# A change to a kernel

A Trainium2 kernel in raw Bass. Each change is traced through the code before it is run; then its result is given, and at the end why.

## The inputs

From the reference program:

~~~python
kernel_name = 'mk_gnn_ffn_d4_gnn_r32_e10b88'
~~~

The reference program's inputs, by name, type and shape:

~~~text
x: float32 [3125, 256]
src: int32 [53125]
dst: int32 [53125]
edge_attr_8: float32 [53125, 8]
edge_weight: float32 [53125]
L0_gnn_W: float32 [4, 256, 64]
L0_gnn_a_src: float32 [4, 64, 1]
L0_gnn_a_dst: float32 [4, 64, 1]
L0_ffn_router_w: float32 [8, 256]
L0_ffn_w1: float32 [8, 256, 256]
L0_ffn_b1: float32 [8, 256]
L0_ffn_w2: float32 [8, 256, 256]
L0_ffn_b2: float32 [8, 256]
L1_gnn_W_rel: float32 [256, 256]
L1_gnn_b_rel: float32 [256]
L1_gnn_W_root: float32 [256, 256]
L1_gnn_gamma: float32 [256]
L1_gnn_beta: float32 [256]
L1_ffn_W1: float32 [256, 1024]
L1_ffn_b1: float32 [1024]
L1_ffn_Wg: float32 [1024, 8]
L1_ffn_bg: float32 [8]
L1_ffn_Wd: float32 [8, 1024, 256]
L1_ffn_bd: float32 [8, 256]
L2_gnn_W1: float32 [256, 256]
L2_gnn_as1: float32 [256]
L2_gnn_ad1: float32 [256]
L2_gnn_b1: float32 [256]
L2_gnn_W2: float32 [256, 256]
L2_gnn_as2: float32 [256]
L2_gnn_ad2: float32 [256]
L2_gnn_b2: float32 [256]
L2_gnn_W3: float32 [256, 256]
L2_gnn_as3: float32 [256]
L2_gnn_ad3: float32 [256]
L2_gnn_b3: float32 [256]
L2_ffn_Wr: float32 [256, 8]
L2_ffn_br: float32 [8]
L2_ffn_ln_g: float32 [8, 256]
L2_ffn_ln_b: float32 [8, 256]
L2_ffn_W1: float32 [8, 256, 1024]
L2_ffn_b1: float32 [8, 1024]
L2_ffn_W2: float32 [8, 1024, 256]
L2_ffn_b2: float32 [8, 256]
L3_gnn_c1_w1: float32 [256, 256]
L3_gnn_c1_b1: float32 [256]
L3_gnn_c1_w2: float32 [256, 256]
L3_gnn_c1_b2: float32 [256]
L3_gnn_c1_g: float32 [256]
L3_gnn_c1_b: float32 [256]
L3_gnn_bn1_g: float32 [256]
L3_gnn_bn1_b: float32 [256]
L3_gnn_c2_w1: float32 [256, 256]
L3_gnn_c2_b1: float32 [256]
L3_gnn_c2_w2: float32 [256, 256]
L3_gnn_c2_b2: float32 [256]
L3_gnn_c2_g: float32 [256]
L3_gnn_c2_b: float32 [256]
L3_gnn_bn2_g: float32 [256]
L3_gnn_bn2_b: float32 [256]
L3_ffn_Wr: float32 [256, 8]
L3_ffn_br: float32 [8]
L3_ffn_W1: float32 [8, 256, 512]
L3_ffn_b1: float32 [8, 512]
L3_ffn_W2: float32 [8, 512, 256]
L3_ffn_b2: float32 [8, 256]
L3_ffn_gamma: float32 [256]
L3_ffn_beta: float32 [256]
~~~

## The kernel

This version passes the check below. Parts that the changes do not touch are left out, as marked.

~~~python
from contextlib import ExitStack
import concourse.bass as bass
from concourse import mybir
F32 = mybir.dt.float32
BF16 = mybir.dt.bfloat16
I32 = mybir.dt.int32
I16 = mybir.dt.int16
U16 = mybir.dt.uint16
ALU = mybir.AluOpType
ACT = mybir.ActivationFunctionType
AX_X = mybir.AxisListType.X
RMAX = bass.bass_isa.ReduceOp.max
N, E, C = 3125, 53125, 256
P = 125
T = N // P
CH = E // P
KH = C // 128
GT = 5
# ... lines 19 to 21 left out
SPAN_T = 2
SPANS_N = -(-T // SPAN_T)
R_CH = CH // T
ROUNDS = CH // R_CH
WIN = 160
assert ROUNDS * R_CH == CH
U = 18
UC = 3
PAD = max(U, R_CH)
BIG = 1.0e30
# ... lines 32 to 34 left out
NX = 8
HEADS = 4
HO = C // HEADS
LN_EPS = 1e-5
class Phase:
    count = 0
# ... lines 41 to 49 left out
    def __exit__(self, *args):
        done = self.stack.__exit__(*args)
# ... lines 52 to 54 left out
    def sb(self, name, shape, dt=F32):
        return self.stack.enter_context(self.nc.sbuf_tensor(self.tag + name, shape, dt))
    def psum(self, name, shape, dt=F32):
        return self.stack.enter_context(self.nc.psum_tensor(self.tag + name, shape, dt))
    def sem(self, name):
        self.sems.append(self.nc.alloc_semaphore(self.tag + name))
        return self.sems[-1]
    def block(self):
        return self.stack.enter_context(self.nc.Block())
class Steps:
    def __init__(self, eng, sem, base=0):
        self.eng, self.sem, self.base, self.n = eng, sem, base, 0
    def __call__(self, ins):
        self.n += 1
        ins.then_inc(self.sem, 1)
        self.eng.wait_ge(self.sem, self.base + self.n)
# ... lines 71 to 76 left out
class Graph:
    def __init__(self, nc, stack):
        def sb(name, shape, dt=F32):
            return stack.enter_context(nc.sbuf_tensor(name, shape, dt))
        self.src = sb("src_col", [P, CH + PAD], I32)
        self.dst = sb("dst_col", [P, CH + PAD], I32)
        self.dstf = sb("dst_value", [P, CH + PAD])
        self.weight = sb("edge_weight_col", [P, CH + PAD])
        self.iota = sb("node_number", [P, N + WIN], I16)
# ... lines 86 to 90 left out
    def rounds_of(self, eng, j, spans=True):
        own = self.range[0:1, int(spans)]
        most = -(-CH // (U if spans else UC))
        rounds = eng.value_load(own[:, 1, tile(j)], min_val=1, max_val=most)
        before = eng.value_load(own[:, 2, tile(j)], min_val=0, max_val=most * T)
# ... lines 96 to 102 left out
        count = eng.value_load(self.windows[0:1, 1, tile(r)], min_val=1, max_val=most)
        before = eng.value_load(self.windows[0:1, 2, tile(r)], min_val=0, max_val=most * ROUNDS)
        return first, count, before
def window_at(nc, first, w):
    at = nc.s_assert_within(first + w * WIN, 0, N - 1, skip_runtime_bounds_check_because="a round's last window starts at or before its last destination")
# ... lines 108 to 110 left out
def load_graph(nc, g, src, dst, weight, x, X):
    with Phase(nc) as ph:
# ... lines 113 to 121 left out
        scratch = ph.sb("scratch", [T, CH])
# ... lines 123 to 131 left out
        made = ph.sem("made")
        counted = ph.sem("counted")
        step = ph.sem("step")
# ... lines 135 to 138 left out
        block = ph.block()
        @block.sync
        def _(sp):
            sp.wait_ge(cleared, 4)
            sp.dma_start(g.dst[:, 0:CH], dst).then_inc(loaded, 16)
            sp.dma_start(g.src[:, 0:CH], src).then_inc(loaded, 16)
            sp.dma_start(g.weight[:, 0:CH], weight).then_inc(loaded, 16)
            sp.dma_start(X[:], rows(x)).then_inc(x_loaded, 16)
            sp.wait_ge(x_loaded, 16)
        @block.gpsimd
        def _(pool):
            pool.memset(g.ident[:], 0.0).then_inc(made, 1)
            pool.wait_ge(made, 1)
            pool.affine_select(out=g.ident[:], in_=g.ident[:], compare_op=ALU.not_equal, fill=1.0, base=0,
                               pattern=[[-1, 128]], channel_multiplier=1).then_inc(made, 1)
# ... lines 154 to 160 left out
        def _(pe):
            pe.wait_ge(made, 2)
            pe.wait_ge(reached, 1)
            for h in range(2):
                last = pe.transpose(turned[:, h, 0:T], reach[:, h:h + 1], g.ident[0:T, 0:T])
            last.then_inc(reach_turned, 1)
        @block.vector
        def _(dve):
# ... lines 169 to 211 left out
            for m, (n, u) in enumerate(((T, UC), (SPANS_N, U))):
                own = g.range[0:1, m]
# ... lines 214 to 242 left out
    then(dve.scalar_tensor_tensor(out=var[:], in0=diff[:], scalar=0.25, in1=var[:], op0=ALU.mult, op1=ALU.add))
# ... lines 244 to 248 left out
def normalize(nc, g, X, XT, XN=None, unit_rows=False, twice=False, table=None):
    with Phase(nc) as ph:
# ... lines 251 to 262 left out
        step = ph.sem("step")
# ... lines 264 to 268 left out
        kept = ph.sem("kept")
        stored = ph.sem("stored")
        block = ph.block()
        if table is not None:
            @block.sync
            def _(sp):
                with sp.Fori(0, NG) as i:
                    sp.wait_ge(slot_kept, (i + 2) * GT)
                    sp.dma_start(table[bass.ds(i * GN, GN), :].rearrange("(t p) c -> p t c", p=P),
                                 XN[:, bass.ds(i * GT, GT), :]).then_inc(stored, 16)
                sp.wait_ge(stored, 16 * NG)
        @block.vector
        def _(dve):
# ... lines 282 to 288 left out
            if unit_rows:
                then(dve.tensor_tensor(b[:], rstd[:], rstd[:], ALU.mult))
                then(dve.tensor_tensor(b[:], b[:], var[:], ALU.mult))
                dve.tensor_scalar(b[:], b[:], float(C), None, ALU.mult).then_inc(var_ready, 1)
# ... lines 293 to 305 left out
            with dve.Fori(0, NG) as i:
                for k in range(GT):
# ... lines 308 to 311 left out
                    dve.tensor_scalar(slot[:, k], X[:, tile(t), :].rearrange("p a c -> p (a c)"), mean[:, tile(t)], rstd[:, tile(t)],
                                      ALU.subtract, ALU.mult).then_inc(slot_ready, 1)
        @block.scalar
        def _(act):
            act.sem_inc(slot_kept, GT)
            act.sem_inc(kept, GT)
# ... lines 318 to 322 left out
            with act.Fori(0, NG) as i:
                for k in range(GT):
# ... lines 325 to 329 left out
                    act.activation(XT[:, :, nodes(i * GT + k)],
                                   turned[:, k, 0:KH * P].rearrange("p (h n) -> p h n", h=KH), ACT.Copy).then_inc(kept, 1)
        @block.tensor
        def _(pe):
            pe.sem_inc(slot_turned, GT)
            with pe.Fori(0, NG) as i:
                for k in range(GT):
                    pe.wait_ge(slot_ready, i * GT + k + 1)
                    pe.wait_ge(kept, i * GT + k + 1)
                    for h in range(KH):
# ... lines 340 to 346 stand in the diff
    with Phase(nc) as ph:
        w = ph.sb("w", [128, KH, full])
        vec = ph.sb("vec", [128, max(len(fold), 1), width])
        prod = ph.sb("prod", [128, width])
        b_row = ph.sb("b_row", [1, width])
        slot = ph.sb("slot", [128, GT, KH, P])
        acc = ph.psum("acc", [P, GT, 512])
        loaded = ph.sem("loaded")
        folded = ph.sem("folded")
        slot_ready = ph.sem("slot_ready")
        multiplied = ph.sem("multiplied")
        kept = ph.sem("kept")
# ... lines 359 to 361 left out
        block = ph.block()
        @block.sync
        def _(sp):
            sp.dma_start(w[:, :, 0:width], weight.rearrange("(h p) n -> p h n", p=128)).then_inc(loaded, 16)
            if bias is not None:
                sp.dma_start(b_row[:], bias).then_inc(loaded, 16)
            for n, (_, v) in enumerate(fold):
                sp.dma_start(vec[:, n], v.partition_broadcast(128)).then_inc(loaded, 16)
            if table:
                with sp.Fori(0, NG) as i:
                    sp.wait_ge(kept, (i + 2) * GT)
                    for dram, lo, n in table:
                        sp.dma_start(dram[bass.ds(i * GN, GN), :].rearrange("(t p) c -> p t c", p=P),
                                     out[:, bass.ds(i * GT, GT), lo:lo + n]).then_inc(stored, 16)
                sp.wait_ge(stored, 16 * NG * len(table))
        @block.vector
        def _(dve):
            dve.wait_ge(loaded, 16 * n_loads)
            then = Steps(dve, folded)
            at = width
            for n, (heads, _) in enumerate(fold):
                for h in range(KH):
                    then(dve.tensor_tensor(prod[:], w[:, h, 0:width], vec[:, n], ALU.mult))
                    then(dve.tensor_reduce(w[:, h, at:at + heads], prod[:].rearrange("p (a c) -> p a c", a=heads), AX_X, ALU.add))
                at += heads
            with dve.Fori(0, NG) as i:
# ... lines 388 to 393 stand in the diff
            pe.wait_ge(loaded, 16 * n_loads)
            if n_folds:
                pe.wait_ge(folded, n_folds)
            with pe.Fori(0, NG) as i:
                for k in range(GT):
                    pe.wait_ge(slot_ready, i * GT + k + 1)
                    pe.wait_ge(kept, i * GT + k + 1)
                    for h in range(KH):
                        last = pe.matmul(acc[:, k, 0:full], slot[:, k, h], w[:, h], start=(h == 0),
                                         stop=(h == KH - 1 and bias is None))
# ... lines 404 to 407 left out
        def _(act):
            act.sem_inc(kept, GT)
            with act.Fori(0, NG) as i:
                for k in range(GT):
                    act.wait_ge(multiplied, (i + 1) * GT + k + 1)
                    act.activation(out[:, tile(i * GT + k), :].rearrange("p a c -> p (a c)"), acc[:, k, 0:full],
                                   ACT.Relu if relu else ACT.Copy).then_inc(kept, 1)
def supply_indices(nc, g, eng, index, index_ready, free, copy):
    def span(j):
        first, rounds, before = g.chunks_of(eng, j)
        with eng.Fori(0, rounds) as i:
            c = chunk_at(nc, first, i)
            for k in range(U):
                eng.wait_ge(free[k], before + i)
                copy(index[:, k:k + 1], g.src[:, bass.ds(c + k, 1)]).then_inc(index_ready, 1)
    with eng.Fori(0, SPANS_N) as j:
        span(j)
def gather_messages(g, pool, table, message, message_ready, index, index_ready):
    total = pool.value_load(g.range[0:1, 1, 2, SPANS_N:SPANS_N + 1], min_val=SPANS_N, max_val=-(-CH // U) * SPANS_N)
    with pool.Fori(0, total) as i:
        for k in range(U):
            pool.wait_ge(index_ready, i * U + k + 1)
            pool.nop(nofuse=True)
            pool.indirect_dma_start(message[:, k, :], None, table,
                                    bass.IndirectOffsetOnAxis(ap=index[:, k:k + 1], axis=0)).then_inc(message_ready[k], 16)
def aggregate(nc, g, table, AT):
    with Phase(nc) as ph:
        index = ph.sb("index", [P, R_CH], I32)
        message = ph.sb("message", [P, R_CH, C])
        spread = ph.sb("spread", [P, R_CH, WIN])
        acc = ph.psum("acc", [128, KH, 512])
        index_ready = ph.sem("index_ready")
# ... lines 440 to 443 left out
        block = ph.block()
        @block.scalar
        def _(act):
            with act.Fori(0, ROUNDS) as r:
                before = g.windows_of(act, r)[2]
                for k in range(R_CH):
                    act.wait_ge(used[k], before)
                    act.copy(index[:, k:k + 1], g.src[:, bass.ds(r * R_CH + k, 1)]).then_inc(index_ready, 1)
        @block.gpsimd
        def _(pool):
            with pool.Fori(0, ROUNDS) as r:
                for k in range(R_CH):
                    pool.wait_ge(index_ready, r * R_CH + k + 1)
                    pool.nop(nofuse=True)
                    pool.indirect_dma_start(message[:, k, :], None, table,
                                            bass.IndirectOffsetOnAxis(ap=index[:, k:k + 1], axis=0)).then_inc(message_ready[k], 16)
        @block.vector
        def _(dve):
            dve.memset(AT[:], 0.0).then_inc(added, 1)
            with dve.Fori(0, ROUNDS) as r:
                first, count, before = g.windows_of(dve, r)
                with dve.Fori(0, count) as w:
                    window = window_at(nc, first, w)
                    for k in range(R_CH):
                        dve.wait_ge(used[k], before + w)
                        dve.tensor_scalar(spread[:, k], g.iota[:, window], g.dstf[:, bass.ds(r * R_CH + k, 1)],
                                          g.weight[:, bass.ds(r * R_CH + k, 1)], ALU.is_equal, ALU.mult).then_inc(spread_ready, 1)
# ... lines 471 to 475 left out
        def _(pe):
            with pe.Fori(0, ROUNDS) as r:
                first, count, before = g.windows_of(pe, r)
                with pe.Fori(0, count) as w:
                    pe.wait_ge(added, before + w + 1)
                    for k in range(R_CH):
                        pe.wait_ge(spread_ready, (before + w) * R_CH + k + 1)
                        pe.wait_ge(message_ready[k], r * 16 + 16)
                        for h in range(KH):
                            last = pe.matmul(acc[:, h, 0:WIN], message[:, k, h * 128:(h + 1) * 128], spread[:, k],
                                             start=(k == 0), stop=(k == R_CH - 1))
# ... lines 487 to 501 stand in the diff
        zero16 = ph.sb("zero16", [P, P], BF16)
        total = ph.sb("total", [P, N], U16)
# ... lines 504 to 517 stand in the diff
        tile_done = ph.sem("tile_done")
        tile_kept = ph.sem("tile_kept")
        looped = ph.sem("looped")
# ... lines 521 to 538 stand in the diff
            dve.tensor_copy(ident16[:], g.ident[0:P, 0:P]).then_inc(setup, 1)
            dve.memset(zero16[:], 0.0).then_inc(setup, 1)
# ... lines 541 to 552 stand in the diff
                    c = chunk_at(nc, first, i, UC)
                    for k in range(UC):
                        dve.wait_ge(used[k], before + i)
                        dve.tensor_scalar(to[:, k], g.iota[:, nodes(j)], g.dstf[:, bass.ds(c + k, 1)], None,
# ... lines 557 to 579 stand in the diff
            with pe.Fori(0, T) as j:
                rounds, before = g.rounds_of(pe, j, spans=False)
                pe.wait_ge(tile_kept, j)
                for b, (lo, hi) in enumerate(SPANS):
                    pe.matmul(acc[:, b, 0:hi - lo], zero16[:], finite(g, lo, hi), start=True, stop=False)
                pe.nop(nofuse=True)
                with pe.Fori(0, rounds) as i:
                    for k in range(UC):
                        pe.wait_ge(ready, (before + i) * (2 * UC) + 2 * k + 2)
                        for b, (lo, hi) in enumerate(SPANS):
                            last = pe.matmul(acc[:, b, 0:hi - lo], to[:, k], from_[:, k, lo:hi], start=False, stop=False)
                        last.then_inc(used[k], 1)
                for b, (lo, hi) in enumerate(SPANS):
                    last = pe.matmul(acc[:, b, 0:hi - lo], zero16[:], finite(g, lo, hi), start=False, stop=True)
                last.then_inc(tile_done, 1)
        @block.scalar
        def _(act):
            with act.Fori(0, T) as j:
                act.wait_ge(tile_done, j + 1)
                act.wait_ge(stored, j * 16)
# ... lines 600 to 607 stand in the diff
                for matrix in expert_rows:
                    sp.dma_start(matrix[bass.ds(v * UN, UN), :].rearrange("(a p) c -> p a c", p=P),
                                 g.zeros[:, 0:C].unsqueeze(1).to_broadcast([P, UT, C])).then_inc(zeroed, 16)
            with sp.Fori(0, T) as j:
                sp.wait_ge(looped, j + 1)
                sp.dma_start(counts[nodes(j), :], total[:]).then_inc(stored, 16)
            sp.wait_ge(zeroed, 32 * (UNITS_MOST + 1))
            sp.wait_ge(stored, 16 * T)
def attend_edges(nc, g, table, prob, X):
    W = C + HEADS
    LAST_SPAN = SPANS_N - 1
    assert LAST_SPAN % 2 == 0
    with Phase(nc) as ph:
        index = ph.sb("index", [P, U], I32)
# ... lines 622 to 626 left out
        acc = ph.psum("acc", [P, 2 * SPAN_T, 512])
        index_ready = ph.sem("index_ready")
# ... lines 629 to 633 left out
        step = ph.sem("step")
        acc_free = ph.sem("acc_free")
        block = ph.block()
        LAST = 3 + SPAN_T
        @block.gpsimd
        def _(pool):
            gather_messages(g, pool, table, message, message_ready, index, index_ready)
        @block.scalar
        def _(act):
            supply_indices(nc, g, act, index, index_ready, message_used, act.copy)
        @block.vector
        def _(dve):
            def feed(j):
                first, rounds, before = g.chunks_of(dve, j)
                with dve.Fori(0, rounds) as i:
                    c = chunk_at(nc, first, i)
                    for k in range(U):
                        dve.wait_ge(used[k], before + i)
                        dve.tensor_scalar(spread[:, k], g.iota[:, nodes(j * SPAN_T, SPAN_T)], g.dstf[:, bass.ds(c + k, 1)], None,
                                          ALU.is_equal).then_inc(spread_ready, 1)
                        dve.tensor_copy(scaled[:, k, C:W], prob[:, bass.ds(c + k, 1), :].rearrange("p a h -> p (a h)")).then_inc(spread_ready, 1)
# ... lines 655 to 702 left out
def softmax_steps(dve, then, act_ready, act_done, count, logits, prob, peak, total, n_rows):
    full = [logits.shape[0], n_rows, logits.shape[-1]]
# ... lines 705 to 710 left out
def first_largest(dve, then, values, order, pick, key, peak, n_rows):
    full = [values.shape[0], n_rows, values.shape[-1]]
# ... lines 713 to 717 left out
def route(nc, g, logits, picks, weight, guard=None):
    K = len(picks)
    with Phase(nc) as ph:
        order_i = ph.sb("order_i", [P, T, NX], I32)
        order = ph.sb("order", [P, T, NX])
        prob = ph.sb("prob", [P, T, NX])
# ... lines 724 to 726 left out
        counted = ph.sem("counted")
        step = ph.sem("step")
        shifted = ph.sem("shifted")
        raised = ph.sem("raised")
        block = ph.block()
        @block.gpsimd
        def _(pool):
            pool.iota(order_i[:], pattern=[[0, T], [-1, NX]], base=NX, channel_multiplier=0).then_inc(counted, 1)
        @block.scalar
        def _(act):
            act.wait_ge(shifted, 1)
            act.activation(prob[:], prob[:], ACT.Exp).then_inc(raised, 1)
# ... lines 739 to 759 left out
def place(nc, g, picks, slot, plan):
    K = len(picks)
    MORE = N // UN
    with Phase(nc) as ph:
# ... lines 764 to 773 left out
        acc = ph.psum("acc", [P, 2, 512])
        made = ph.sem("made")
        picked = ph.sem("picked")
        counted = ph.sem("counted")
        step = ph.sem("step")
        block = ph.block()
        @block.gpsimd
        def _(pool):
            pool.memset(earlier[:], 1.0).then_inc(made, 1)
            pool.wait_ge(made, 1)
            pool.affine_select(out=earlier[:], in_=earlier[:], compare_op=ALU.is_gt, fill=0.0, base=0,
                               pattern=[[1, P]], channel_multiplier=-1).then_inc(made, 1)
            pool.iota(edge_i[:], pattern=[[UN, MORE]], base=UN, channel_multiplier=0).then_inc(made, 1)
        @block.tensor
        def _(pe):
            pe.wait_ge(made, 3)
            pe.wait_ge(picked, 1)
            pe.matmul(acc[:, 0, 0:T * NX], earlier[:], both[:].rearrange("p t e -> p (t e)"), start=True, stop=True)
            pe.matmul(acc[:, 1, 0:T * NX], g.ones[0:P, :], both[:].rearrange("p t e -> p (t e)"), start=True, stop=True).then_inc(counted, 1)
# ... lines 793 to 831 left out
def deal_rows(nc, XN, slot, K, dealt):
    with Phase(nc) as ph:
        index = ph.sb("index", [P, GT, K], I32)
        sent = ph.sb("sent", [P, GT, C])
        index_ready = ph.sem("index_ready")
        sent_ready = ph.sem("sent_ready")
        stored = [ph.sem(f"stored{k}") for k in range(GT)]
        block = ph.block()
        @block.vector
        def _(dve):
            with dve.Fori(0, NG) as i:
                for t in range(GT):
                    dve.wait_ge(stored[t], i * (16 * K))
                    dve.tensor_copy(index[:, t], slot[:, tile(i * GT + t), 0:K].rearrange("p a k -> p (a k)")).then_inc(index_ready, 1)
        @block.scalar
        def _(act):
            with act.Fori(0, NG) as i:
                for t in range(GT):
                    act.wait_ge(stored[t], i * (16 * K))
                    act.copy(sent[:, t], XN[:, tile(i * GT + t), :].rearrange("p a c -> p (a c)")).then_inc(sent_ready, 1)
# ... lines 852 to 863 left out
def collect_rows(nc, made, slot, weight, K, X, keep=None):
    R = GT * K
    BLOCKS = [(k, first, count) for k in range(K) for first, count in PARTS]
    with Phase(nc) as ph:
        index = ph.sb("index", [P, K, GT], I32)
        got = ph.sb("got", [P, R, C])
        index_ready = ph.sem("index_ready")
        gathered = [ph.sem(f"gathered{n}") for n in range(R)]
        used = ph.sem("used")
        kept = ph.sem("kept")
        block = ph.block()
        @block.scalar
        def _(act):
            with act.Fori(0, NG) as i:
                for k, first, count in BLOCKS:
                    act.wait_ge(used, i * R + k * GT + first + count)
                    act.copy(index[:, k, first:first + count],
                             slot[:, bass.ds(i * GT + first, count), k:k + 1].rearrange("p t a -> p (t a)")).then_inc(index_ready, 1)
        @block.gpsimd
        def _(pool):
            with pool.Fori(0, NG) as i:
                for n, (k, first, count) in enumerate(BLOCKS):
                    pool.wait_ge(index_ready, i * len(BLOCKS) + n + 1)
                    pool.nop(nofuse=True)
                    for t in range(first, first + count):
                        pool.indirect_dma_start(got[:, k * GT + t, :], None, made,
                                                bass.IndirectOffsetOnAxis(ap=index[:, k, t:t + 1], axis=0)).then_inc(gathered[k * GT + t], 16)
# ... lines 891 to 905 left out
def experts_on_units(nc, g, dealt, made, plan, w1, b1, w2, b2, hidden, gain=None, offset=None):
    HC = hidden // 128
    one_up = w1.shape[0] == 1
    with Phase(nc) as ph:
# ... lines 910 to 924 left out
        rows_loaded = ph.sem("rows_loaded")
# ... lines 926 to 932 left out
        block = ph.block()
# ... lines 934 to 1039 left out
def sparse_experts(nc, g, logits, XN, X, scratch, K, guard=None, keep=False, **weights):
    dealt, made = scratch
    with ExitStack() as st:
        weight = st.enter_context(nc.sbuf_tensor(f"weight{Phase.count}", [P, T, K], F32))
# ... lines 1044 to 1051 left out
        collect_rows(nc, made, slot, weight, K, X, keep=XN if keep else None)
def experts(nc, g, XT, share, out, w1, b1, w2, hidden, gain=None, offset=None, pairs=4, choose=None):
    HC = hidden // 128
    with Phase(nc) as ph:
# ... lines 1056 to 1072 left out
        block = ph.block()
# ... lines 1074 to 1123 left out
        def _(act):
            with act.Fori(0, pairs) as q:
                for s in range(2):
# ... lines 1127 to 1130 left out
                    with act.Fori(0, NG) as i:
# ... lines 1132 to 1134 left out
                        for first, count in PARTS:
                            for c in range(HC):
                                act.wait_ge(up_done, unit * UP + n + 1)
                                act.activation(hid[:, c, first * P:(first + count) * P], up[:, n % 3, 0:count * P], ACT.Gelu,
                                               bias=b1s[:, s, c:c + 1]).then_inc(hid_ready, 1)
# ... lines 1140 to 1167 left out
        acc = ph.psum("acc", [128, 4, 512])
        loaded = ph.sem("loaded")
        multiplied = ph.sem("multiplied")
        kept = ph.sem("kept")
        block = ph.block()
        @block.sync
        def _(sp):
            for m, (weight, _) in enumerate(inputs):
                sp.dma_start(w[:, m], weight.rearrange("(h p) n -> p h n", p=128)).then_inc(loaded, 16)
            sp.dma_start(b[:], bias).then_inc(loaded, 16)
# ... lines 1178 to 1200 left out
def norm_over_nodes(nc, g, F, gamma, beta, relu, add=None):
# ... lines 1202 to 1212 left out
        step = ph.sem("step")
# ... lines 1214 to 1219 left out
        summed = ph.sem("summed")
        block = ph.block()
        @block.sync
        def _(sp):
            sp.dma_start(gb[:, 0], gamma).then_inc(loaded, 16)
            sp.dma_start(gb[:, 1], beta).then_inc(loaded, 16)
# ... lines 1226 to 1266 left out
        block = ph.block()
        @block.scalar
        def _(act):
            with act.Fori(0, NG) as i:
                for k in range(GT):
                    act.wait_ge(slot_turned, i * GT + k + 1)
                    act.activation(slot[:, k], F[:, :, nodes(i * GT + k)], ACT.Copy).then_inc(slot_ready, 1)
# ... lines 1274 to 1284 left out
        def _(dve):
            dve.sem_inc(added, GT)
            with dve.Fori(0, NG) as i:
                for k in range(GT):
                    dve.wait_ge(slot_turned, (i + 1) * GT + k + 1)
                    o = X[:, tile(i * GT + k), :].rearrange("p a c -> p (a c)")
                    dve.tensor_tensor(o, o, turned[:, k, 0:C], ALU.add).then_inc(added, 1)
def hidden_logits(nc, g, XT, w1, b1, wg, bg, logits):
    hidden = w1.shape[-1]
    HC = hidden // 128
    with Phase(nc) as ph:
# ... lines 1296 to 1310 left out
        kept = ph.sem("kept")
        block = ph.block()
        UP = 2 * HC
        @block.sync
        def _(sp):
            sp.dma_start(w1s[:], w1.rearrange("(h p) n -> p h n", p=128)).then_inc(loaded, 16)
            sp.dma_start(b1s[:], b1).then_inc(loaded, 16)
            sp.dma_start(wgs[:], wg.rearrange("(h p) n -> p h n", p=128)).then_inc(loaded, 16)
            sp.dma_start(bgs[:], bg).then_inc(loaded, 16)
# ... lines 1320 to 1344 left out
        def _(act):
            act.wait_ge(loaded, 64)
            with act.Fori(0, NG) as i:
                for m, (first, count) in enumerate(PARTS):
                    act.wait_ge(gate_done, i * 2)
                    for c in range(HC):
                        act.wait_ge(up_done, i * UP + m * HC + c + 1)
                        act.activation(hid[:, m, c, 0:count * P], up[:, c % 4, 0:count * P], ACT.Gelu,
                                       bias=b1s[:, c:c + 1]).then_inc(hid_ready, 1)
# ... lines 1354 to 1365 left out
def attend_nodes(nc, g, counts, XT, weight, a_src, a_dst, bias, out):
    W = 6
    with Phase(nc) as ph:
# ... lines 1369 to 1380 left out
        H = ph.sb("H", [P, T, C + 1])
        S = ph.sb("S", [P, N])
        count = ph.sb("count", [P, 3, N], U16)
# ... lines 1384 to 1392 left out
        acc = ph.psum("acc", [P, 2, 512])
# ... lines 1394 to 1415 left out
        block = ph.block()
# ... lines 1417 to 1594 left out
def gelu_rows(nc, g, R, XT=None, X=None):
    with Phase(nc) as ph:
# ... lines 1597 to 1600 left out
        kept = ph.sem("kept")
        block = ph.block()
        @block.scalar
        def _(act):
            with act.Fori(0, NG) as i:
                for k in range(GT):
                    act.wait_ge(slot_turned, i * GT + k + 1)
                    act.activation(slot[:, k], R[:, tile(i * GT + k), :].rearrange("p a c -> p (a c)"), ACT.Gelu).then_inc(raised, 1)
# ... lines 1609 to 1620 left out
            def _(dve):
                dve.sem_inc(kept, GT)
                with dve.Fori(0, NG) as i:
                    for k in range(GT):
                        dve.wait_ge(slot_turned, (i + 1) * GT + k + 1)
                        dve.tensor_copy(XT[:, :, nodes(i * GT + k)],
                                        turned[:, k, 0:KH * P].rearrange("p (h n) -> p h n", h=KH)).then_inc(kept, 1)
        else:
            @block.vector
            def _(dve):
                dve.sem_inc(slot_turned, GT)
                with dve.Fori(0, NG) as i:
                    for k in range(GT):
                        dve.wait_ge(raised, i * GT + k + 1)
                        o = X[:, tile(i * GT + k), :].rearrange("p a c -> p (a c)")
                        dve.tensor_tensor(o, o, slot[:, k], ALU.add).then_inc(slot_turned, 1)
CAPACITY = float(-(-N * 125 // (100 * NX)))
def route_whole(nc, g, XT, weight, bias, number, share):
    with Phase(nc) as ph:
# ... lines 1640 to 1645 left out
        prob = ph.sb("prob", [1, 1, NX])
# ... lines 1647 to 1649 left out
        pick = ph.sb("pick", [1, 1, NX])
# ... lines 1651 to 1655 left out
        acc = ph.psum("acc", [P, 512])
        loaded = ph.sem("loaded")
        counted = ph.sem("counted")
        step = ph.sem("step")
        mean_ready = ph.sem("mean_ready")
        multiplied = ph.sem("multiplied")
        shifted = ph.sem("shifted")
# ... lines 1663 to 1665 left out
        block = ph.block()
        @block.sync
        def _(sp):
            sp.dma_start(w[:], weight.rearrange("(h p) n -> p h n", p=128)).then_inc(loaded, 16)
            sp.dma_start(b[:, 0], bias).then_inc(loaded, 16)
        @block.gpsimd
        def _(pool):
            pool.iota(order_i[:], pattern=[[0, 1], [-1, NX]], base=NX, channel_multiplier=0).then_inc(counted, 1)
        @block.tensor
        def _(pe):
            pe.wait_ge(loaded, 32)
            pe.wait_ge(mean_ready, 1)
            for h in range(KH):
                last = pe.matmul(acc[0:1, 0:NX], mean[:, h:h + 1], w[:, h], start=(h == 0), stop=(h == KH - 1))
            last.then_inc(multiplied, 1)
            pe.wait_ge(top_ready, 1)
            pe.matmul(acc[:, 64:66], g.ones[0:1, :], top2[:, 0], start=True, stop=True).then_inc(multiplied, 1)
        @block.scalar
        def _(act):
            for n, x in enumerate((prob, prob2, top2)):
                act.wait_ge(shifted, n + 1)
                act.activation(x[:], x[:], ACT.Exp).then_inc(raised, 1)
# ... lines 1688 to 1718 left out
def route_biases(nc, g, number, share, bias, out):
    with Phase(nc) as ph:
        b = ph.sb("b", [P, 2, C])
        loaded = ph.sem("loaded")
        step = ph.sem("step")
        block = ph.block()
        @block.sync
        def _(sp):
            for n in range(2):
                e = sp.value_load(number[0:1, n:n + 1], min_val=0, max_val=NX - 1)
                sp.dma_start(b[:, n], bias[bass.ds(e, 1), :].rearrange("a c -> (a c)").partition_broadcast(P)).then_inc(loaded, 16)
        @block.vector
        def _(dve):
            then = Steps(dve, step)
            dve.wait_ge(loaded, 32)
            then(dve.tensor_scalar(b[:, 0], b[:, 0], share[:, 0, 0:1], None, ALU.mult))
            then(dve.scalar_tensor_tensor(out=b[:, 0], in0=b[:, 1], scalar=share[:, 0, 1:2], in1=b[:, 0], op0=ALU.mult, op1=ALU.add))
            then(dve.tensor_tensor(out[:], out[:], b[:, 0].unsqueeze(1).to_broadcast([P, T, C]), ALU.add))
def add_layer_norm(nc, g, R, gamma, beta, X, result):
    with Phase(nc) as ph:
# ... lines 1739 to 1749 left out
        step = ph.sem("step")
# ... lines 1751 to 1758 left out
        block = ph.block()
        @block.sync
        def _(sp):
            sp.dma_start(gain[:, 0], gamma.partition_broadcast(P)).then_inc(loaded, 16)
            sp.dma_start(gain[:, 1], beta.partition_broadcast(P)).then_inc(loaded, 16)
            with sp.Fori(0, NG) as i:
                sp.wait_ge(added, (i + 1) * GT)
                sp.dma_start(result[bass.ds(i * GN, GN), :].rearrange("(t p) c -> p t c", p=P), X[:, bass.ds(i * GT, GT), :]).then_inc(stored, 16)
            sp.wait_ge(stored, 16 * NG)
        @block.gpsimd
        def _(pool):
            pool.wait_ge(loaded, 32)
            pool.tensor_tensor(X[:], X[:], gain[:, 1].unsqueeze(1).to_broadcast([P, T, C]), ALU.add).then_inc(offset_added, 1)
        @block.scalar
        def _(act):
# ... lines 1774 to 1776 left out
            with act.Fori(0, NG) as i:
                for k in range(GT):
                    t = i * GT + k
                    o = R[:, tile(t), :].rearrange("p a c -> p (a c)")
                    act.activation(o, o, ACT.Identity, bias=minus[:, tile(t)], scale=rstd[:, tile(t)]).then_inc(normed, 1)
        @block.vector
        def _(dve):
# ... lines 1784 to 1792 left out
            dve.sem_inc(scales_ready, 1)
# ... lines 1794 to 1799 left out
                    xt = X[:, tile(t), :].rearrange("p a c -> p (a c)")
                    dve.wait_ge(normed, t + 1)
                    dve.tensor_tensor(o, o, gain[:, 0], ALU.mult).then_inc(gained, 1)
                    dve.wait_ge(gained, t + 1)
                    dve.tensor_tensor(xt, xt, o, ALU.add).then_inc(added, 1)
def lay_out(inputs):
    import numpy as np
    def own(a):
        return np.ascontiguousarray(a)
    a = {k: np.asarray(v) for k, v in inputs.items()}
# ... lines 1810 to 1815 stand in the diff
    out["L0_ffn_router"] = own(a["L0_ffn_router_w"].T)
    out["L0_ffn_w1"] = own(a["L0_ffn_w1"])
    out["L0_ffn_b1"] = own(a["L0_ffn_b1"].reshape(NX, -1, 128).transpose(2, 0, 1))
    out["L0_ffn_w2"] = own(a["L0_ffn_w2"])
    out["L0_ffn_b2"] = own(a["L0_ffn_b2"])
    out["L1_gnn_W_rel"] = own(a["L1_gnn_W_rel"].T)
    out["L1_gnn_W_root"] = own(a["L1_gnn_W_root"].T)
    for name in ("b_rel", "gamma", "beta"):
        out["L1_gnn_" + name] = own(a["L1_gnn_" + name].reshape(KH, 128).T)
# ... lines 1825 to 1838 left out
    for n in "12":
# ... lines 1840 to 1842 left out
        for name in (f"c{n}_b2", f"c{n}_g", f"c{n}_b", f"bn{n}_g", f"bn{n}_b"):
            out["L3_gnn_" + name] = own(a["L3_gnn_" + name].reshape(KH, 128).T)
    out["L3_ffn_Wr"] = own(a["L3_ffn_Wr"])
    out["L3_ffn_br"] = own(a["L3_ffn_br"].reshape(1, NX))
    out["L3_ffn_b1"] = own(a["L3_ffn_b1"].reshape(NX, -1, 128).transpose(2, 0, 1))
    for name in ("gamma", "beta"):
        out["L3_ffn_" + name] = own(a["L3_ffn_" + name])
    return out
def build(nc, arrays, begin=0, end=8):
    d = {name: nc.dram_tensor("in_" + name, a.shape, mybir.dt.from_np(a.dtype), kind="ExternalInput").ap()
# ... lines 1853 to 1860 stand in the diff
        X = top.enter_context(nc.sbuf_tensor("X", [P, T, C], F32))
        XT = top.enter_context(nc.sbuf_tensor("XT", [128, KH, N], F32))
        g = Graph(nc, top)
        load_graph(nc, g, d["src"], d["dst"], d["edge_weight"], d["x"], X)
# ... lines 1865 to 1876 stand in the diff
                XN = st.enter_context(nc.sbuf_tensor("XN0", [P, T, C], F32))
                logits = st.enter_context(nc.sbuf_tensor("logits0", [P, T, NX], F32))
                normalize(nc, g, X, XT, XN)
                project(nc, g, XT, d["L0_ffn_router"], logits)
                sparse_experts(nc, g, logits, XN, X, scratch, K=2, guard=1e-12, keep=True, hidden=C,
                               **{name: d["L0_ffn_" + name] for name in ("w1", "b1", "w2", "b2")})
        if begin <= 2 < end:
            with ExitStack() as st:
                XN = st.enter_context(nc.sbuf_tensor("XN1", [P, T, C], F32))
                AT = st.enter_context(nc.sbuf_tensor("AT1", [128, KH, N + WIN], F32))
# ... lines 1887 to 1892 left out
        if begin <= 3 < end:
            with ExitStack() as st:
                XN = st.enter_context(nc.sbuf_tensor("XN1f", [P, T, C], F32))
                logits = st.enter_context(nc.sbuf_tensor("logits1", [P, T, NX], F32))
# ... lines 1897 to 1900 left out
        if begin <= 4 < end:
            normalize(nc, g, X, XT, unit_rows=True)
            for n in "123":
                with ExitStack() as st:
                    R = st.enter_context(nc.sbuf_tensor("R2" + n, [P, T, C], F32))
# ... lines 1906 to 1910 left out
        if begin <= 5 < end:
            with ExitStack() as st:
                XN = st.enter_context(nc.sbuf_tensor("XN2", [P, T, C], F32))
                logits = st.enter_context(nc.sbuf_tensor("logits2", [P, T, NX], F32))
# ... lines 1915 to 1918 left out
        if begin <= 6 < end:
            with ExitStack() as st:
# ... lines 1921 to 1923 left out
                for n in "12":
                    c = "L3_gnn_c" + n
                    with ExitStack() as s2:
                        H = s2.enter_context(nc.sbuf_tensor("H3" + n, [P, T, C], F32))
# ... lines 1928 to 1933 left out
        if begin <= 7 < end:
            with ExitStack() as st:
                XN = st.enter_context(nc.sbuf_tensor("XN3", [P, T, C], F32))
                number = st.enter_context(nc.sbuf_tensor("number", [1, 2], I32))
# ... lines 1938 to 1952 left out
~~~

## The check

Each version is built for the chip and then run in the instruction-level simulator with its race detector on. The run must end, and the outputs must be finite and agree with the reference within bounds. A version can fail by a data race, a semaphore race, a deadlock, NaN or inf, wrong values, a read of memory that it has not written, or a refusal by the build. The simulator fills memory that was never written with NaN and refuses most reads of bytes that still belong to an earlier tile.

## Change 1, to the kernel above

~~~diff
--- before.py
+++ after.py
@@ -340,7 +340,7 @@
                         last = pe.transpose(turned[:, k, h * P:(h + 1) * P], slot[:, k, h * 128:(h + 1) * 128],
                                             g.ident[0:P, 0:P])
                     last.then_inc(slot_turned, 1)
-def project(nc, g, XT, weight, out, bias=None, relu=False, table=None, fold=()):
+def project(nc, g, XT, weight, out, bias=None, relu=False, table=None, fold=(), att=None):
     width = weight.shape[-1]
     extra = sum(heads for heads, _ in fold)
     full = width + extra
@@ -388,6 +388,9 @@
                 for k in range(GT):
                     dve.wait_ge(multiplied, i * GT + k + 1)
                     dve.tensor_copy(slot[:, k], XT[:, :, nodes(i * GT + k)]).then_inc(slot_ready, 1)
+            if att is not None:
+                dve.wait_ge(kept, GT + T)
+                then(dve.tensor_copy(att[:], out[:, :, width:full]))
         @block.tensor
         def _(pe):
             pe.sem_inc(multiplied, GT)
@@ -487,15 +490,133 @@
                         last.then_inc(used[k], 1)
 def finite(g, lo, hi):
     return g.iota[:, lo:hi].bitcast(BF16)
-def edge_logits_and_counts(nc, g, tables, prob, counts, expert_rows):
-    SL = CH // T
-    HALVES = ((0, SL - SL // 2), (SL - SL // 2, SL // 2))
-    with Phase(nc) as ph:
-        index = ph.sb("index", [P, 2, SL], I32)
-        got = ph.sb("got", [P, 2, SL, HEADS])
-        logit = ph.sb("logit", [P, CH, HEADS])
+LK = 5
+LE = LK * P
+PIECES = CH // (LK * LK)
+assert PIECES * LK * LK == CH
+def edge_logits(nc, g, att, flat, rows_of, prob):
+    lo_row, hi_row = rows_of
+    with Phase(nc) as ph:
+        own = ph.sb("own", [P, 2, CH], I32)
+        value = ph.sb("value", [P, 2, CH])
+        hi_value = ph.sb("hi_value", [P, 2, CH])
+        lo16 = ph.sb("lo16", [P, 2, CH], BF16)
+        hi16 = ph.sb("hi16", [P, 2, CH], BF16)
+        number_i = ph.sb("number_i", [128, 1], I32)
+        number = ph.sb("number", [128, 1])
+        fit = ph.sb("fit", [32, T])
+        values = ph.sb("values", [P, 2, HEADS, T])
+        misfit = ph.sb("misfit", [32, HEADS, T], BF16)
+        lo = ph.sb("lo", [128, LK, LE], BF16)
+        hi = ph.sb("hi", [32, LK, LE], BF16)
+        one_lo = ph.sb("one_lo", [128, LK, LE])
+        one_hi = ph.sb("one_hi", [32, LK, LE], BF16)
+        found = ph.sb("found", [P, 2 * CH, HEADS])
         part_max = ph.sb("part_max", [P, 1])
         full_max = ph.sb("full_max", [P, 1])
+        acc = ph.psum("acc", [P, LK, 512])
+        own_loaded = ph.sem("own_loaded")
+        counted = ph.sem("counted")
+        step = ph.sem("step")
+        split = ph.sem("split")
+        rows_stored = ph.sem("rows_stored")
+        rows_loaded = [ph.sem(f"rows_loaded{k}") for k in range(LK)]
+        made = ph.sem("made")
+        looked = ph.sem("looked")
+        picked = ph.sem("picked")
+        max_ready = ph.sem("max_ready")
+        max_joined = ph.sem("max_joined")
+        shifted = ph.sem("shifted")
+        done = ph.sem("done")
+        block = ph.block()
+        @block.sync
+        def _(sp):
+            for n in range(2):
+                sp.dma_start(own[:, n], flat[n]).then_inc(own_loaded, 16)
+            sp.wait_ge(split, 1)
+            sp.dma_start(lo_row.rearrange("(n p c) -> p n c", n=2, p=P), lo16[:]).then_inc(rows_stored, 16)
+            sp.dma_start(hi_row.rearrange("(n p c) -> p n c", n=2, p=P), hi16[:]).then_inc(rows_stored, 16)
+            sp.wait_ge(rows_stored, 32)
+            with sp.Fori(0, 2 * PIECES) as i:
+                for k in range(LK):
+                    edges = bass.ds(i * (LK * LE) + k * LE, LE)
+                    sp.wait_ge(made, (i * LK + k + 1) * 2)
+                    sp.dma_start(lo[:, k], lo_row[edges].partition_broadcast(128)).then_inc(rows_loaded[k], 16)
+                    sp.dma_start(hi[:, k], hi_row[edges].partition_broadcast(32)).then_inc(rows_loaded[k], 16)
+        @block.gpsimd
+        def _(pool):
+            pool.iota(number_i[:], pattern=[[1, 1]], base=0, channel_multiplier=1).then_inc(counted, 1)
+            pool.wait_ge(max_ready, 1)
+            pool.partition_all_reduce(full_max[:], part_max[:], P, RMAX).then_inc(max_joined, 1)
+        @block.vector
+        def _(dve):
+            then = Steps(dve, step)
+            dve.sem_inc(made, 2 * LK)
+            dve.sem_inc(picked, LK)
+            dve.wait_ge(own_loaded, 32)
+            then(dve.tensor_copy(value[:], own[:]))
+            then(dve.tensor_scalar(hi_value[:], value[:], 4195.0, None, ALU.mult))
+            then(dve.tensor_copy(own[:], hi_value[:]))
+            then(dve.tensor_scalar(own[:], own[:], 19, None, ALU.arith_shift_right))
+            then(dve.tensor_copy(hi_value[:], own[:]))
+            then(dve.tensor_copy(hi16[:], hi_value[:]))
+            then(dve.scalar_tensor_tensor(out=lo16[:], in0=hi_value[:], scalar=float(-P), in1=value[:], op0=ALU.mult, op1=ALU.add))
+            dve.sem_inc(split, 1)
+            dve.wait_ge(counted, 1)
+            then(dve.tensor_copy(number[:], number_i[:]))
+            then(dve.tensor_scalar(fit[:], g.iota[0:32, 0:T], number[0:32, 0:1], None, ALU.is_equal))
+            for h in range(HEADS):
+                then(dve.tensor_scalar(misfit[:, h], fit[:], 1.0, BIG, ALU.subtract, ALU.mult))
+            for n in range(2):
+                then(dve.tensor_copy(values[:, n], att[:, :, n * HEADS:(n + 1) * HEADS].rearrange("p t h -> p h t")))
+            dve.sem_inc(made, 2 * LK)
+            dve.wait_ge(made, 4 * LK)
+            def make(i, k):
+                dve.wait_ge(rows_loaded[k], (i + 1) * 32)
+                dve.wait_ge(looked, i * LK + k + 1)
+                dve.tensor_scalar(one_lo[:, k], lo[:, k], number[:, 0:1], None, ALU.is_equal).then_inc(made, 1)
+                dve.tensor_scalar(one_hi[:, k], hi[:, k], number[0:32, 0:1], None, ALU.is_equal).then_inc(made, 1)
+            def pick(i, k):
+                dve.wait_ge(looked, i * LK + k + LK + 1)
+                dve.tensor_reduce(found[:, bass.ds(i * (LK * LK) + k * LK, LK), :].rearrange("p c h -> p (c h)"),
+                                  acc[:, k, 0:LK * HEADS * T].rearrange("p (x t) -> p x t", t=T), AX_X, ALU.max).then_inc(picked, 1)
+            make(0, 0)
+            with dve.Fori(0, 2 * PIECES - 1) as i:
+                for k in range(LK):
+                    make(i + (k + 1) // LK, (k + 1) % LK)
+                    pick(i, k)
+            for k in range(LK):
+                if k < LK - 1:
+                    make(2 * PIECES - 1, k + 1)
+                pick(2 * PIECES - 1, k)
+            dve.wait_ge(picked, LK + 2 * PIECES * LK)
+            logit = found[:, 0:CH]
+            then(dve.tensor_tensor(logit, logit, found[:, CH:2 * CH], ALU.add))
+            then(dve.scalar_tensor_tensor(out=logit, in0=logit, scalar=0.2, in1=logit, op0=ALU.mult, op1=ALU.max))
+            then(dve.tensor_tensor(logit, logit, g.weight[:, 0:CH].unsqueeze(2).to_broadcast([P, CH, HEADS]), ALU.mult))
+            dve.tensor_reduce(part_max[:], logit.rearrange("p c h -> p (c h)"), AX_X, ALU.max).then_inc(max_ready, 1)
+            dve.wait_ge(max_joined, 1)
+            dve.tensor_scalar(logit, logit, full_max[:, 0:1], None, ALU.subtract).then_inc(shifted, 1)
+            dve.memset(prob[:, CH:CH + PAD, :], 0.0)
+        @block.tensor
+        def _(pe):
+            pe.sem_inc(looked, LK)
+            for n in range(2):
+                with pe.Fori(n * PIECES, (n + 1) * PIECES) as i:
+                    for k in range(LK):
+                        pe.wait_ge(made, (i * LK + k + 1) * 2 + 4 * LK)
+                        pe.wait_ge(picked, i * LK + k + 1)
+                        for u in range(LK):
+                            at = acc[:, k, u * HEADS * T:(u + 1) * HEADS * T]
+                            pe.matmul(at, one_lo[0:P, k, u * P:(u + 1) * P], values[:, n].rearrange("p h t -> p (h t)"), start=True, stop=False)
+                            last = pe.matmul(at, one_hi[0:T, k, u * P:(u + 1) * P], misfit[0:T].rearrange("p h t -> p (h t)"), start=False, stop=True)
+                        last.then_inc(looked, 1)
+        @block.scalar
+        def _(act):
+            act.wait_ge(shifted, 1)
+            act.activation(prob[:, 0:CH, :], found[:, 0:CH], ACT.Exp).then_inc(done, 1)
+def count_edges(nc, g, counts, expert_rows):
+    with Phase(nc) as ph:
         srcf = ph.sb("srcf", [P, CH + PAD])
         from_ = ph.sb("from", [P, UC, N], BF16)
         to = ph.sb("to", [P, UC, P], BF16)
@@ -504,14 +625,6 @@
         ident16 = ph.sb("ident16", [P, P], U16)
         has_loop = ph.sb("has_loop", [P, T])
         acc = ph.psum("acc", [P, len(SPANS), 512])
-        index_ready = [ph.sem(f"index_ready{m}") for m in range(2)]
-        gathered = [ph.sem(f"gathered{m}") for m in range(2)]
-        summed = ph.sem("summed")
-        step = ph.sem("step")
-        max_ready = ph.sem("max_ready")
-        max_joined = ph.sem("max_joined")
-        shifted = ph.sem("shifted")
-        done = ph.sem("done")
         setup = ph.sem("setup")
         ready = ph.sem("ready")
         used = [ph.sem(f"used{k}") for k in range(UC)]
@@ -521,18 +634,6 @@
         zeroed = ph.sem("zeroed")
         stored = ph.sem("stored")
         block = ph.block()
-        @block.gpsimd
-        def _(pool):
-            with pool.Fori(0, T) as r:
-                for m, (lo, count) in enumerate(HALVES):
-                    pool.wait_ge(index_ready[m], 2 * r + 2)
-                    pool.nop(nofuse=True)
-                    for k in range(lo, lo + count):
-                        for n in range(2):
-                            pool.indirect_dma_start(got[:, n, k, :], None, tables[n],
-                                                    bass.IndirectOffsetOnAxis(ap=index[:, n, k:k + 1], axis=0)).then_inc(gathered[m], 16)
-            pool.wait_ge(max_ready, 1)
-            pool.partition_all_reduce(full_max[:], part_max[:], P, RMAX).then_inc(max_joined, 1)
         @block.vector
         def _(dve):
             dve.tensor_copy(srcf[:], g.src[:]).then_inc(setup, 1)
@@ -541,12 +642,6 @@
             dve.memset(has_loop[:, 0:LOOPED], 1.0).then_inc(setup, 1)
             dve.memset(has_loop[:, LOOPED:T], 0.0).then_inc(setup, 1)
             dve.wait_ge(setup, 5)
-            def supply(r, m):
-                lo, count = HALVES[m]
-                dve.tensor_copy(index[:, 0, lo:lo + count], g.src[:, bass.ds(r * SL + lo, count)]).then_inc(index_ready[m], 1)
-                dve.tensor_copy(index[:, 1, lo:lo + count], g.dst[:, bass.ds(r * SL + lo, count)]).then_inc(index_ready[m], 1)
-            supply(0, 0)
-            supply(0, 1)
             with dve.Fori(0, T) as j:
                 first, rounds, before = g.chunks_of(dve, j, spans=False)
                 with dve.Fori(0, rounds) as i:
@@ -557,23 +652,9 @@
                                           ALU.is_equal).then_inc(ready, 1)
                         dve.tensor_scalar(from_[:, k], g.iota[:, 0:N], srcf[:, bass.ds(c + k, 1)], None,
                                           ALU.is_equal).then_inc(ready, 1)
-                for m, (lo, count) in enumerate(HALVES):
-                    dve.wait_ge(gathered[m], (j + 1) * 2 * count * 16)
-                    dve.tensor_tensor(logit[:, bass.ds(j * SL + lo, count), :], got[:, 0, lo:lo + count], got[:, 1, lo:lo + count],
-                                      ALU.add).then_inc(summed, 1)
-                    dve.wait_ge(summed, 2 * j + m + 1)
-                    supply(j + 1, m)
                 dve.wait_ge(tile_kept, j + 1)
                 dve.scalar_tensor_tensor(out=total[:, nodes(j)], in0=ident16[:], scalar=has_loop[:, tile(j)], in1=total[:, nodes(j)],
                                          op0=ALU.mult, op1=ALU.add).then_inc(looped, 1)
-            then = Steps(dve, step)
-            dve.wait_ge(summed, 2 * T)
-            then(dve.scalar_tensor_tensor(out=logit[:], in0=logit[:], scalar=0.2, in1=logit[:], op0=ALU.mult, op1=ALU.max))
-            then(dve.tensor_tensor(logit[:], logit[:], g.weight[:, 0:CH].unsqueeze(2).to_broadcast([P, CH, HEADS]), ALU.mult))
-            dve.tensor_reduce(part_max[:], logit[:].rearrange("p c h -> p (c h)"), AX_X, ALU.max).then_inc(max_ready, 1)
-            dve.wait_ge(max_joined, 1)
-            dve.tensor_scalar(logit[:], logit[:], full_max[:, 0:1], None, ALU.subtract).then_inc(shifted, 1)
-            dve.memset(prob[:, CH:CH + PAD, :], 0.0)
         @block.tensor
         def _(pe):
             pe.wait_ge(setup, 5)
@@ -600,8 +681,6 @@
                 for b, (lo, hi) in enumerate(SPANS):
                     last = act.activation(total[:, lo:hi], acc[:, b, 0:hi - lo], ACT.Copy)
                 last.then_inc(tile_kept, 1)
-            act.wait_ge(shifted, 1)
-            act.activation(prob[:, 0:CH, :], logit[:], ACT.Exp).then_inc(done, 1)
         @block.sync
         def _(sp):
             with sp.Fori(0, UNITS_MOST + 1) as v:
@@ -1810,6 +1889,8 @@
     out = {"x": own(a["x"])}
     for name in ("src", "dst", "edge_weight"):
         out[name] = own(a[name].reshape(CH, P).T)
+    for name in ("src", "dst"):
+        out[name + "_flat"] = own(a[name].reshape(P, CH))
     out["L0_gnn_W"] = own(a["L0_gnn_W"].transpose(1, 0, 2).reshape(C, C))
     out["L0_gnn_a_src"] = own(a["L0_gnn_a_src"].reshape(C))
     out["L0_gnn_a_dst"] = own(a["L0_gnn_a_dst"].reshape(C))
@@ -1853,8 +1934,7 @@
          for name, a in arrays.items()}
     result = nc.dram_tensor("out", (N, C), F32, kind="ExternalOutput").ap()
     table = nc.dram_tensor("node_table", (N, C), F32, kind="Internal").ap()
-    att_src = nc.dram_tensor("att_src", (N, HEADS), F32, kind="Internal").ap()
-    att_dst = nc.dram_tensor("att_dst", (N, HEADS), F32, kind="Internal").ap()
+    rows_of = tuple(nc.dram_tensor(name, (2 * E,), BF16, kind="Internal").ap() for name in ("lo_row", "hi_row"))
     scratch = tuple(nc.dram_tensor(name, ((UNITS_MOST + 1) * UN, C), F32, kind="Internal").ap() for name in ("dealt", "made"))
     counts = nc.dram_tensor("edge_counts", (N, N), U16, kind="Internal").ap()
     with ExitStack() as top:
@@ -1865,12 +1945,15 @@
         if begin <= 0 < end:
             normalize(nc, g, X, XT)
             with ExitStack() as st:
-                H = st.enter_context(nc.sbuf_tensor("H", [P, T, C + 2 * HEADS], F32))
-                project(nc, g, XT, d["L0_gnn_W"], H, fold=((HEADS, d["L0_gnn_a_src"]), (HEADS, d["L0_gnn_a_dst"])),
-                        table=((table, 0, C), (att_src, C, HEADS), (att_dst, C + HEADS, HEADS)))
-            with ExitStack() as st:
                 prob = st.enter_context(nc.sbuf_tensor("prob", [P, CH + PAD, HEADS], F32))
-                edge_logits_and_counts(nc, g, (att_src, att_dst), prob, counts, scratch)
+                with ExitStack() as s2:
+                    att = s2.enter_context(nc.sbuf_tensor("att", [P, T, 2 * HEADS], F32))
+                    with ExitStack() as s3:
+                        H = s3.enter_context(nc.sbuf_tensor("H", [P, T, C + 2 * HEADS], F32))
+                        project(nc, g, XT, d["L0_gnn_W"], H, fold=((HEADS, d["L0_gnn_a_src"]), (HEADS, d["L0_gnn_a_dst"])),
+                                table=((table, 0, C),), att=att)
+                    edge_logits(nc, g, att, (d["src_flat"], d["dst_flat"]), rows_of, prob)
+                count_edges(nc, g, counts, scratch)
                 attend_edges(nc, g, table, prob, X)
         if begin <= 1 < end:
             with ExitStack() as st:
~~~

### Trace

1. The diff, hunk by hunk.
 - `project` gains `att`. After its loop the vector engine waits `kept >= GT + T` and copies `out[:, :, width:full]` into `att`.
 - `edge_logits_and_counts` is split. The new `edge_logits` adds tiles `own` to `found`, a five-bank `acc`, and the semaphores `split`, `rows_stored`, `rows_loaded[k]`, `made`, `looked`, `picked`. `count_edges` keeps the counting.
 - The gathers, `supply`, and the softmax tail leave `count_edges`.
 - `lay_out` adds `src_flat` and `dst_flat`.
 - `build` replaces the DRAM tables `att_src`/`att_dst` with `lo_row`/`hi_row` and nests `prob`, `att`, `H`.

2. Is `att` complete when copied? `kept` starts with `act.sem_inc(kept, GT)`, which is 5, and gains one per node tile, 25 in all. The wait is for 30, which is every activation into `out`. The copy goes through `then`, so the vector engine waits for it. PE waits `folded, n_folds`, a threshold which the late extra increment cannot disturb. This closes.

3. Constants: CH = 425, LK = 5, LE = 625, PIECES = 17, and 17*25 = 425. There are 34 trips covering 34*5*5 = 850 columns of `found`, which is `2 * CH`. Edge layout: column i*25+k*5+u, partition m is edge col*125+m, matching `a[name].reshape(CH, P).T`. The flat form stores `(n p c)` contiguously, so the row is in edge order.

4. Does the division hold? `hi_value = v * 4195`, shifted by 19. For v = 3124 the product is 13105180, below 2^24, and 25*524288 = 13107200, so hi = 24. For v = 125 the product is 524375, above 524288, so hi = 1. A value 125q-1 stays below q*524288 while 87q < 4195, true to q = 25. `lo` is at most 124, exact in bf16. The arithmetic is sound.

5. The lookup matmuls: `one_lo[0:P...]` and `values` are fp32 with K = 125; `one_hi[0:T...]` and `misfit[0:T]` are bf16 with K = 25. Each group writes 100 columns of bank k, `start=True` then `start=False` consecutively. A later `start=True` in that bank clears bits only, and the earlier group is already finished, so its data stay. Each group adds 0 at the true t and -1e30 elsewhere; the max over t picks the wanted value. Finite.

6. `looked` and `picked`. PE adds 5 to `looked`; the vector engine adds 5 to `picked`. `make(0,0)` waits looked 1, met at once. `pick(0,0)` waits 6, which is the first PE group. `make(1,0)` waits 6, the reuse of slot 0. PE at (1,0) waits picked 6, the first pick. Last: `pick(33,4)` waits 33*5+4+6 = 175, and looked ends at 5+170 = 175. The final `picked` wait is 5+170. All agree.

7. `made`, the reuse of `lo[:, k]`. The vector engine runs `dve.sem_inc(made, 2 * LK)` at the start (10), and later a second `dve.sem_inc(made, 2 * LK)` followed by `dve.wait_ge(made, 4 * LK)` (20). Each `make` then adds 2: `make(0,0)` takes it to 22.
 PE accounts for both: `(i * LK + k + 1) * 2 + 4 * LK` is 22 at (0,0).
 Sync waits `made, (i * LK + k + 1) * 2`. At i = 0 this is 2 to 10, met by the first increment. At i = 1, k = 0 it is 12, and at k = 4 it is 20. Is 12 reached only after `make(0,0)` has read slot 0? No: the second `sem_inc` already gives 20.
 The value that shows `make(0,0)` finished is 22, so sync at (1,0) is one whole lap early. In the middle, (10,0) waits 102, while `make(9,0)` completes at 20+46*2 = 112. The last lap waits up to 340, against 350 needed.

8. Does another wait in sync hold it back? In the loop the queue issues `lo`, then `hi`, with only the `made` wait; nothing on `rows_loaded`, `looked` or PE appears there. `rows_stored` is waited for once before the loop. So the DMAs for i = 1 into `lo[:, 0]` and `hi[:, 0]` can be issued while those for i = 0 are in flight, and before the vector engine reads i = 0. The Trainium skill's DMA page states that two DMAs through one engine are not ordered and that only a completion semaphore orders them. The `make(0,0)` wait of 32 on `rows_loaded[0]` says nothing to sync.

9. Is the window actually reached? The second `sem_inc` comes after a few short vector operations following `split`. Sync meanwhile does two DRAM stores and waits for both, then issues ten loads. By the time it asks for 12, `made` is probably already 20, while `make(0,0)` still waits for its first load. Even if sync had to wait for the second increment, it would still be released without any `make`. The overwrite of slot 0 is therefore unordered on every schedule.

10. A second consequence: `make(0,0)` waits `rows_loaded[0] >= 32`. With two laps in flight, `lo` of lap 0 (16) and `lo` of lap 1 (16) could reach 32 without `hi` of lap 0. That is also a semaphore ambiguity, arising from the same early release.

11. Remaining places. `edge_logits` tiles come to about 60 KB per partition, beside X, XT and the graph of well under 100 KB; no space trouble. PSUM takes five banks. `count_edges` loses `summed` and `gathered` waits, but these served only removed buffers; `tile_kept` and `stored` remain. `prob` is written fully: 0 to CH by `activation`, the pad by `memset`. `number` is written through `then` before `make`.

12. Weighing: the lookup arithmetic and the PE handshake hold. The sync wait on `made` omits the second offset of 10, so row loads for trip i+1 overwrite `lo[:, k]` and `hi[:, k]` with no order after trip i's loads and reads. The data race is certain and is expected to be reported first, with the mixed increments of `rows_loaded` as the nearest rival verdict.

Verdict before the run: it fails with a data race (chance of passing: 6 in 100).

### Result

The version failed with a data race.

~~~text
RaceCondition: Single-core race (core 0)
WRITE(p4_lo) without proper synchronization with prior op READ(p4_lo) which is DVE instruction #200, but this WRITE is only synchronized with DVE instructions through #199. The current op is SDMA packets on HWDGE queue of SP (qSPDynamicHW) engines 0,1,2,3,4,5,6,7,8,9,10,11,12,13,14,15 (#26 on engine 0).
Prior Instruction I-1008 : DVE TensorScalarPtr wait:S[p4_looked]>=1 out=[dt.float32@p4_one_lo_set:[[3125, 128], [1, 625]]] in=[dt.bfloat16@p4_lo_set:[[3125, 128], [1, 625]], dt.float32@p4_number_set:[[1, 128], [1, 1]]] op0=AluOpType.is_equal reverse0=False op1=AluOpType.bypass reverse1=False apply_transpose=False is_tensor_scalar_addr=False is_scalar_tensor_tensor=False is_tensor_tensor_scan=False negate_second_output=False  update:S[p4_made]++1
Current Instruction I-914 :  SP DMACopy out=[dt.bfloat16@p4_lo_set:[[3125, 128], [1, 625]], R64[SP_bcreg0_lo:SP_bcreg0_hi]] in=[dt.bfloat16@lo_row_set:R[SP_tmp_912][[0, 128], [1, 625]], R64[SP_bcreg0_lo:SP_bcreg0_hi]] queue=qSPDynamicHW mode=Copy oob_is_err=True cce_op=AluOpType.bypass single_packet=False ant_dge_precooked=True  update:S[p4_rows_loaded0]+=16
~~~

## Trying a fix

Step 7 of the trace found this fault, and steps 8 and 9 show it exposed. `p4_lo` is `lo`; DVE #200, waiting `p4_looked` >= 1, is the first compare of `make(0, 0)`. SP's write counts on `p4_rows_loaded0`; its wait covers DVE only through #199, lacking `2 * LK`.

~~~diff
--- before.py
+++ after.py
@@ -541,5 +541,5 @@
                 for k in range(LK):
                     edges = bass.ds(i * (LK * LE) + k * LE, LE)
-                    sp.wait_ge(made, (i * LK + k + 1) * 2)
+                    sp.wait_ge(made, (i * LK + k + 1) * 2 + 2 * LK)
                     sp.dma_start(lo[:, k], lo_row[edges].partition_broadcast(128)).then_inc(rows_loaded[k], 16)
                     sp.dma_start(hi[:, k], hi_row[edges].partition_broadcast(32)).then_inc(rows_loaded[k], 16)
~~~

At (1, 0) SP now waits for 22, the value after both compares of `make(0, 0)`; every later lap follows likewise, so `rows_loaded[k]` no longer mixes laps. At i = 0 the thresholds are 12 to 20, met by the second `sem_inc`, which depends on no row load, so no deadlock arises. The last threshold is 350, below the final 360. A fault behind the first, in the shift, the lookup values or `count_edges`, is the remaining risk. Chance of passing: 84 in 100.

The patched version passed the check.

The run confirms the arithmetic: no race remains and the run ends (the patched version was not run on a chip). The patch cures the fault, since each refill now counts both compares of its slot's last reader. It gives up one overlap: the first row loads need 12 to 20, so they wait for the second `sem_inc`, after the set-up of `misfit` and `values`, and the first one alone releases none.

## Why change 1 failed

The rule, from the code and the message: a count orders a refill only if it cannot be reached before the slot's last reader has completed, so every starting increment belongs in the threshold. Before the change `dve.wait_ge(summed, 2 * j + m + 1)` came before `supply`, which released the gathers. A chip would be harmed too: the Trainium skill's overview page calls unsynchronised access to one memory a real hazard, so row values could be replaced before comparison.

The trace in hindsight. The forecast was right. Step 7 decided it: sync's 12 against 22 for `make(0,0)`. Recounted, its middle figures (102 against 112) and last figures (340 against 350) hold.

The message bears out step 8: nothing but the `made` wait could order the reload with the read. Step 9's guess that `made` is "probably already 20" was not needed.

Step 10's second fault, mixed increments on `rows_loaded[0]`, was not reported. Its example, both `lo` loads complete without `hi` of lap 0, goes too far: the Trainium skill's DMA page states that an engine's increment lands only after that engine's earlier writes. What can fill the 32 is lap 1's increments from engines that run ahead, while another engine's share of lap 0 is still missing. The patched version does not have it: there sync at (1,0) waits for 22, reached only after `make(0, 0)`, which itself waited for 32.

Step 2 on `n_folds` and step 11 on the graph's space lean partly on left-out lines.

To carry over. When one semaphore both hands out free slots and announces results to another engine, and a change adds a starting increment, recompute every waiter's thresholds: unless another wait already orders it, the refill of a slot must need a count that cannot be reached before its last reader's completion.
